# A change to a kernel

A Trainium2 kernel in raw Bass. Each change is traced through the code before it is run; then its result is given, and at the end why.

## The inputs

From the reference program:

~~~python
kernel_name = 'mk_flamingo_gated_d1_seqx_r2_4315b5'
~~~

The reference program's inputs, by name, type and shape:

~~~text
x: float32 [2, 2048, 512]
ctx_1024: float32 [2, 154, 512]
g_xattn: float32 [1]
g_ffn: float32 [1]
L0_xattn_W_kv: float32 [512, 1024]
L0_xattn_b_kv: float32 [1024]
L0_xattn_W_o: float32 [512, 512]
L0_xattn_b_o: float32 [512]
L0_ffn_router_w: float32 [512, 8]
L0_ffn_router_b: float32 [8]
L0_ffn_w1: float32 [8, 512, 2048]
L0_ffn_b1: float32 [8, 2048]
L0_ffn_w2: float32 [8, 2048, 512]
L0_ffn_b2: float32 [8, 512]
~~~

## The kernel

This version passes the check below. Parts that the changes do not touch are left out, as marked.

~~~python
import concourse.bass as bass
from concourse import mybir
from contextlib import ExitStack
from itertools import islice
F32 = mybir.dt.float32
F32R = mybir.dt.float32r
BF16 = mybir.dt.bfloat16
I32 = mybir.dt.int32
U32 = mybir.dt.uint32
ALU = mybir.AluOpType
ACT = mybir.ActivationFunctionType
AX = mybir.AxisListType
P = 128
B, S, D = 2, 2048, 512
KV = 154
H, DH = 16, 32
E, F, TOPK = 8, 2048, 1024
EPS = 1e-5
SCALE = DH ** -0.5
# ... lines 20 to 25 stand in the diff
TT = TB // P
BLKS = B * S // TB
NT = B * S // P
FC = F // P
BLOCKS = TOPK // TB
SLOTS = TOPK // P
# ... lines 32 to 35 left out
TRIES = (1 << DIGIT) - 1
ROUNDS = SCORE_BITS // DIGIT
UNROLL = 5
HALVES = 2
SUMS = 4
PARTS = 5
class Order:
    def __init__(self, engine, sem):
        self.engine, self.sem, self.base = engine, sem, 0
    def mark(self, instruction):
        instruction.then_inc(self.sem, 1)
        self.base = self.base + 1
    def settled(self):
        self.engine.wait_ge(self.sem, self.base)
    def settled_before(self, met, value):
        self.engine.compute_val(self.base)
        self.engine.wait_ge(met, value)
# ... lines 53 to 58 stand in the diff
    engine.wait_ge(*met)
    for semaphore, value in others:
        engine.wait_ge(semaphore, value)
def attention_block(nc, io, keep):
    with ExitStack() as ctx:
        def sb(name, shape, dt=F32):
            return ctx.enter_context(nc.sbuf_tensor(name, shape, dt))
        def ps(name, shape):
            return ctx.enter_context(nc.psum_tensor(name, shape, F32))
        def sem(name):
            return ctx.enter_context(nc.semaphore(name))
# ... lines 70 to 95 stand in the diff
        rbb = sb("router_b", [P, E])
        gate = sb("attn_gate", [P, 1])
        tg = sb("attn_tanh", [P, 1])
        ones = sb("ones_row", [1, KV])
        neghalf = sb("neg_half", [P, TT])
        eps = sb("eps", [P, TT])
        stats = sb("bn_stats", [P, 2, TT, 6])
        mv = sb("mean_var", [P, 2, TT, 2])
        ve = sb("var_eps", [P, 2, TT])
# ... lines 105 to 110 stand in the diff
        cx = val[:, :, :].rearrange("p (b z) d -> p b z d", b=B)
# ... lines 112 to 120 stand in the diff
        ptr = ps("p_transposed", [P, 512])
        pw = ps("p_out", [P, 512])
        po_t = po[:, :, 0:2 * HC * VW].rearrange("p u (t j w) -> p u t j w", t=2, j=HC)
        router_out = pw[:, 0:TT * E]
        s_ctx, s_wo, s_small = sem("ctx_in"), sem("wo_in"), sem("small_in")
        s_wkv = [sem(f"wkv_in{k}") for k in range(DC)]
        s_x = sem("x_loaded")
# ... lines 128 to 136 stand in the diff
        wo_hi_done, tanh_done, bo_done = sem("wo_hi_done"), sem("tanh_done"), sem("bo_done")
        mv1_ready, mv2_ready = sem("mv1_ready"), sem("mv2_ready")
        rstd1_ready, rstd2_ready = sem("rstd1_ready"), sem("rstd2_ready")
        xn_ready, xb_ready, xn2_ready = sem("xn_ready"), sem("xb_ready"), sem("xn2_ready")
        q_full, q_hi, q_free = sem("queries_T_full"), sem("queries_hi_done"), sem("queries_T_free")
# ... lines 142 to 144 left out
        m_ready, m_full, mt_ready = sem("max_staged_ready"), sem("max_T_full"), sem("max_T_ready")
        l_full, l_free = sem("logits_full"), sem("logits_free")
        o_full, o_free = sem("values_full"), sem("values_free")
        w_full, w_free = sem("out_full"), sem("out_free")
        r_full, r_free = sem("router_full"), sem("router_free")
        NL = HC + 1
        BU = TT * DC * 2
        xr = io["x"].rearrange("b s d -> (b s) d")
        outr = io["out"].rearrange("b s d -> (b s) d")
        xn2_d = io["xn2_d"]
# ... lines 155 to 175 stand in the diff
            b_kv_dram = io["bkv"].rearrange("(o h z d) -> z o h d", o=1, z=2, d=DH)
            with nc.allow_non_contiguous_dma(reason="small rows, once"):
# ... lines 178 to 212 stand in the diff
            store(BLKS - 2, BLKS // B - 1, 0)
# ... lines 214 to 241 stand in the diff
                order.settled()
                pool.tensor_tensor(rstd[:, ln, :], ve[:, ln, :], neghalf[:, :], ALU.pow).then_inc(rstd_ready, 1)
# ... lines 244 to 265 stand in the diff
            start = order.base
            with pool.Fori(0, TURNS) as i:
                order.base = i * (2 * B) + start
                for g, j, b in steps(i):
                    inverse_deviation(g + 1, 0, mv1_ready, rstd1_ready)
                    residual(g + 1, j + b, 1 - b)
                    inverse_deviation(g, 1, mv2_ready, rstd2_ready)
            order.base = start + TURNS * 2 * B
# ... lines 274 to 282 stand in the diff
            act.wait_ge(ctx_pad_ready, 1)
            for b in range(B):
# ... lines 285 to 288 left out
                act.activation(ct[:, b, :, P:2 * P].rearrange("p k (j n) -> p k j n", j=HC)[:, :, :, 0:KR],
                               rest.unsqueeze(2).broadcast_to([P, DC, HC, KR]), ACT.Copy).then_inc(ctx_T_ready, 1)
            for k in range(DC):
                act.wait_ge(s_wkv[k], 16)
                act.activation(wk[:, k, :].rearrange("p (h d) -> p h d", d=DH), wkv[:, k, :, 0, :],
                               ACT.Copy).then_inc(wk_ready, 1)
            act.sem_inc(l_free, 2)
# ... lines 296 to 308 stand in the diff
            def normed(g, t):
# ... lines 310 to 346 stand in the diff
        def _(dve):
            order = Order(dve, dve_order)
# ... lines 349 to 366 stand in the diff
                dve.tensor_copy(vm[:, b, :, 0:DH], main[:, :].rearrange("p (h d) -> p h d", d=DH))
                for j in range(HC):
                    kr = slice(j * DH, j * DH + KR)
# ... lines 370 to 376 stand in the diff
                order.settled_before(s_small, 16 * SMALL)
# ... lines 378 to 391 stand in the diff
                    dve.wait_ge(b_full, g * BU + n + 1)
                    dve.tensor_reduce(mx[:, n // (2 * DC), h:h + 2], pb[:, n % 2, 0:2 * KV].rearrange("p (j n) -> p j n", j=2),
                                      AX.X, ALU.max).then_inc(b_free, 1)
            def stage_maxima(g):
                dve.wait_ge(b_free, (g + 1) * BU + 2)
                order.mark(dve.tensor_copy(mst[:, :, 0:H], mx[:, :, :]))
                order.settled()
                dve.tensor_tensor(mst[:, :, 32:32 + H], mx[:, :, :], mst[:, :, 0:H].bitcast(F32),
                                  ALU.subtract).then_inc(m_ready, 1)
            def values(g, c, u):
                dve.wait_ge(o_full, g * (DC * 2) + c * 2 + u + 1)
                order.mark(dve.reciprocal(rc[:, u, :, :], po_t[:, u, :, :, DH]))
                order.settled()
                dve.tensor_tensor(
                    val[:, 2 * u:2 * u + 2, c * P:(c + 1) * P].rearrange("p t (j d) -> p t j d", d=DH),
                    po_t[:, u, :, :, 0:DH], rc[:, u, :, :].unsqueeze(3).broadcast_to([P, 2, HC, DH]),
                    ALU.mult).then_inc(o_free, 1)
            def values_low(g, c):
# ... lines 410 to 417 stand in the diff
            def result_stats(g, b, t):
                dve.wait_ge(w_free, g * TT + t + 1)
# ... lines 420 to 426 stand in the diff
            def router(g, j, b):
                dve.wait_ge(r_full, g + 1)
                order.mark(dve.tensor_tensor(logits[:, bass.ds(j * TT + b * (S // P), TT), :],
                                             router_out.rearrange("p (t e) -> p t e", e=E),
                                             rbb[:, :].unsqueeze(1).broadcast_to([P, TT, E]), ALU.add))
                order.settled()
                dve.sem_inc(r_free, 1)
            def step(g, j, b, first=False, last=False):
                n = iter(range(0, BU))
                nxt = g + 1
                def some(count):
                    if not last:
                        maxima(nxt, list(islice(n, count)))
# ... lines 440 to 492 stand in the diff
            with dve.Fori(0, TURNS) as i:
# ... lines 494 to 501 left out
        def _(pe):
# ... lines 503 to 523 left out
            def context_values_of(b, beside=lambda: None):
                for z in range(2):
                    out = context_values[b][z]
                    for k in range(DC):
                        pe.matmul(out[:, :], ct[:, b, k, z * P:(z + 1) * P], wkv[:, k, :, 1, :], start=k == 0, stop=False)
                        beside()
# ... lines 530 to 569 stand in the diff
                    t, c, u = n // (2 * DC), n // 2 % DC, n % 2
# ... lines 571 to 577 stand in the diff
                for t in range(TT):
                    done = pe.transpose(ptr[0:MR, t * P:(t + 1) * P], mst[:, t, :].bitcast(F32), ident[:, :])
                done.then_inc(m_full, 1)
            def values_T(g, c):
                pe.wait_ge(o_free, g * (DC * 2) + c * 2 + 4)
                if c in (1, 2):
                    pe.wait_ge(v_free, g * DC + c)
                for t in range(TT):
                    done = pe.transpose(values_in_T[c][:, t * P:(t + 1) * P], val[:, t, c * P:(c + 1) * P], ident[:, :])
                done.then_inc(v_full, 1)
            def project(g, t, beside=lambda: None):
# ... lines 589 to 592 left out
                tok, out = slice(t * P, (t + 1) * P), out_tile[t]
                for c in range(DC):
                    if t == 0:
                        pe.wait_ge(v_free, g * DC + c + 1)
# ... lines 597 to 602 stand in the diff
                pe.wait_ge(xn2_ready, g * TT + t + 1)
                if t == TT - 1:
                    pe.wait_ge(x_free, g * TT + 1)
                for c in range(DC):
                    done = pe.transpose(normed_T[t][:, c * P:(c + 1) * P], xn2[:, t, c * P:(c + 1) * P], ident[:, :])
                done.then_inc(x_full, 1)
            def router(g, t):
# ... lines 610 to 615 left out
                if t == TT - 1:
                    done.then_inc(r_full, 1)
            def step(g, b, first=False, last=False):
                n = iter(range(0, BU))
                nxt = g + 1
# ... lines 621 to 668 stand in the diff
                max_logits(0, 0, list(islice(ns, 1)))
            keys_of(1, beside)
# ... lines 671 to 680 stand in the diff
            step(BLKS - 1, 1, last=True)
# ... lines 682 to 686 left out
def experts_block(nc, io, keep):
    with ExitStack() as ctx:
        def sb(name, shape, dt=F32):
            return ctx.enter_context(nc.sbuf_tensor(name, shape, dt))
        def ps(name, shape):
            return ctx.enter_context(nc.psum_tensor(name, shape, F32))
        def sem(name):
            return ctx.enter_context(nc.semaphore(name))
        ident, logits = keep["ident"], keep["logits"]
# ... lines 696 to 714 left out
        before = sb("before", [P, P], BF16)
# ... lines 716 to 723 left out
        gate = sb("ffn_gate", [P, 1])
        tg = sb("ffn_tanh", [P, 1])
        thr = sb("threshold_bits", [P, E], I32)
        cnt = sb("count", [P, E])
# ... lines 728 to 746 left out
        py = ps("p_results", [P, TT, 512])
        ptr = ps("p_tokens_T", [P, 512])
        pc = ps("p_counts", [P, 512])
        ex_te, scores_te = (v.rearrange("p e t -> p (e t)").rearrange("p (t e) -> p t e", e=E) for v in (ex, rest))
        s_small = sem("small_in2")
# ... lines 752 to 756 left out
        consts_ready, b1_full, b1_done, tanh_done = sem("consts_ready2"), sem("b1_full"), sem("b1_done"), sem("tanh_done2")
# ... lines 758 to 764 left out
        up_done, relu_done, lo_done, down_done = sem("up_done"), sem("relu_done"), sem("hidden_lo_done"), sem("down_done")
# ... lines 766 to 782 left out
            def load(e, c):
                waits(sp, (s_small, 32), (w_lo, e * FC + c + 1))
                slot = c % RING
                sp.dma_start(raw[:, slot, 0:D].rearrange("p (k f) -> p k f", k=DC),
                             w1r[bass.ds(e * D, D), c * P:(c + 1) * P].rearrange("(k p) f -> p k f", p=P))\
                    .then_inc(s_raw[slot], 16)
                sp.dma_start(raw[:, slot, D:2 * D], w2r[bass.ds(e * F + c * P, P), :]).then_inc(s_raw[slot], 16)
# ... lines 790 to 914 left out
        def _(dve):
# ... lines 916 to 1077 left out
            order.base = start + ORDERED * (E - 1)
# ... lines 1079 to 1084 stand in the diff
            flat_mask = mask.rearrange("p m e t -> p (m e t)")
            with pe.Fori(0, ROUNDS // UNROLL) as i:
                for k in range(UNROLL):
# ... lines 1088 to 1093 left out
                    done.then_inc(counted, 1)
            pe.wait_ge(mask_ready, HALVES * ROUNDS + 2)
            pe.matmul(pc[:, :], ones[:, :], flat_mask, start=True, stop=True).then_inc(counted, 1)
            pe.matmul(ptr[:, 0:E * NT], before[:, :], flat_mask[:, E * NT:2 * E * NT], start=True, stop=True).then_inc(counted, 1)
            pe.wait_ge(mask_ready, HALVES * ROUNDS + 3)
# ... lines 1099 to 1105 stand in the diff
                    pe.wait_ge(carried_ready, e + 1)
                for t in range(NT // 2):
                    tile = half * (NT // 2) + t
                    done = pe.matmul(pc[:, 0:PARTS * SLOTS], onehot_p[:, t, :],
# ... lines 1110 to 1167 left out
def build(nc, io):
    with ExitStack() as ctx:
        keep = {"ident": ctx.enter_context(nc.sbuf_tensor("identity", [P, P], F32)),
                "logits": ctx.enter_context(nc.sbuf_tensor("router_logits", [P, NT, E], F32))}
        io["xn2_d"] = nc.dram_tensor("normed_rows", [B * S, D], F32).ap()
# ... lines 1173 to 1177 left out
def kernel(**inputs):
# ... lines 1179 to 1182 left out
    arrays, io = {}, {}
    for short, name in _INS.items():
        a = np.ascontiguousarray(inputs[name])
        arrays[f"in_{short}"] = a
        io[short] = nc.dram_tensor(f"in_{short}", a.shape, mybir.dt.from_np(a.dtype), kind="ExternalInput").ap()
# ... lines 1188 to 1191 left out
~~~

## The check

Each version is built for the chip and then run in the instruction-level simulator with its race detector on. The run must end, and the outputs must be finite and agree with the reference within bounds. A version can fail by a data race, a semaphore race, a deadlock, NaN or inf, wrong values, a read of memory that it has not written, or a refusal by the build. The simulator fills memory that was never written with NaN and refuses most reads of bytes that still belong to an earlier tile.

## Change 1, to the kernel above

~~~diff
--- before.py
+++ after.py
@@ -20,6 +20,7 @@
 DC = D // P
 HC = P // DH
 KR = KV - P
+STACK = 3 * DH + 2
 MR = 32 + H
 VW = DH + 1
 TB = 512
@@ -53,6 +54,8 @@
         self.engine.wait_ge(self.sem, self.base)
 def is_zero(count):
     return isinstance(count, int) and count == 0
+def is_one(count):
+    return isinstance(count, int) and count == 1
 def waits(engine, met, *others):
     for _, value in others:
         engine.compute_val(value)
@@ -70,26 +73,22 @@
         ident, logits = keep["ident"], keep["logits"]
         xin = sb("x_in", [P, TT, D])
         x = sb("x_block", [P, B, TT, D])
-        xn = sb("x_normed", [P, TT, D])
         xn2 = sb("x_normed2", [P, TT, D])
-        qh = sb("q_hi", [P, B, DC, TB], F32R)
-        ql = sb("q_lo", [P, B, DC, TB], F32R)
+        qh = sb("q_hi", [P, DC, TB], F32R)
+        ql = sb("q_lo", [P, DC, TB], F32R)
+        qs = sb("q_stack", [P, H, TB], F32R)
+        ks = sb("k_stack", [P, B, H, P], F32R)
+        kr = sb("k_rest_stack", [P, B, H, P], F32R)
         pt = sb("probs", [P, 2, HC + 1, TB])
-        val = sb("values", [P, TT, D])
         vh = sb("values_hi", [P, DC, TB], F32R)
         vl = sb("values_lo", [P, DC, TB], F32R)
         woh = sb("wo_hi", [P, DC, D], F32R)
         wol = sb("wo_lo", [P, DC, D], F32R)
         kh = sb("k_hi", [P, B, DC, HC, KV], F32R)
-        kl = sb("k_lo", [P, B, DC, HC, P], F32R)
-        khr = sb("k_rest_hi", [P, B, DC, HC, DH], F32R)
-        klr = sb("k_rest_lo", [P, B, DC, HC, DH], F32R)
         vm = sb("v_main", [P, B, H, VW])
         vr = sb("v_rest", [P, B, DC, HC, VW])
-        selm = sb("minus_head", [P, H, P], F32R)
-        selr = sb("minus_head_rest", [P, DC, HC, DH], F32R)
         mst = sb("max_staged", [P, TT, MR], F32R)
-        mt = sb("max_T", [P, B, TB], F32R)
+        mt = sb("max_T", [P, TB], F32R)
         x2t = sb("x2_T", [P, 2, DC, P])
         tgbo = sb("gated_b_o", [P, D])
         rw = sb("router_w", [P, DC, E])
@@ -105,6 +104,7 @@
         rstd = sb("rstd", [P, 2, TT])
         mx = sb("max_logit", [P, TT, H])
         rc = sb("recip_sum", [P, 2, 2, HC])
+        val = xn2
         pt_flat = pt[:, :, :, :].rearrange("p a b n -> p (a b n)")
         wkv = pt_flat[:, 0:DC * 2 * D].rearrange("p (k h z d) -> p k h z d", k=DC, z=2, d=DH)
         b_kv = pt_flat[0:1, DC * 2 * D:(DC + 1) * 2 * D].rearrange("p (z n) -> p z n", z=2)
@@ -112,9 +112,8 @@
         wk = val
         ct = x[:, 1, :, :].rearrange("p (b k) n -> p b (k n)", b=B).rearrange(
             "p b (k n) -> p b k n", n=2 * P)
-        wo_raw = x[:, 0, :, :]
-        sel_raw = xn2[:, :, :].rearrange("p t (u n) -> p (t u) n", n=P)
-        selr_raw = x2t[:, 0, :, :].rearrange("p c (j r) -> p c j r", j=HC)
+        wo_raw = val
+        kc_hi, kc_lo = ([v[:, :, b * 2 * P:b * 2 * P + KV] for b in range(B)] for v in (vh, vl))
         pb = ps("p_max", [P, 2, 512])
         pl = ps("p_logits", [P, 2, 512])
         po = ps("p_values", [P, 2, 512])
@@ -128,9 +127,11 @@
         s_x1st = [sem(f"x1_stored{b}") for b in range(B)]
         s_xn2st = sem("xn2_stored")
         pool_order, dve_order = sem("pool_order"), sem("dve_order")
-        consts_ready, sel_ready, sel_split = sem("consts_ready"), sem("sel_ready"), sem("sel_split")
+        consts_ready, stacks_ready = sem("consts_ready"), sem("stack_constants_ready")
+        s_keys = [sem(f"keys_stacked{b}") for b in range(B)]
+        s_qa, s_qb, s_m = sem("queries_stacked"), sem("last_queries_stacked"), sem("maxima_stacked")
         ctx_pad_ready = sem("ctx_pad_ready")
-        zeroed, low_zeroed = sem("zeroed"), sem("low_parts_zeroed")
+        zeroed = sem("zeroed")
         ctx_T_full, ctx_T_ready, wk_ready = sem("ctx_T_full"), sem("ctx_T_ready"), sem("wk_ready")
         k_full, kh_ready, kl_ready = sem("keys_full"), sem("keys_hi_ready"), sem("keys_lo_ready")
         kv_full, v_ready, wol_ready = sem("context_values_full"), sem("context_values_ready"), sem("wo_lo_ready")
@@ -155,21 +156,25 @@
         block = ctx.enter_context(nc.Block())
         def rows(dram, j, b):
             return dram[bass.ds(j * TB + b * S, TB), :].rearrange("(t p) d -> p t d", p=P)
+        def by_chunk(heads):
+            return heads.rearrange("p (c j) n -> p c j n", j=HC)
         def steps(i):
             return [(i * B + 1 + k, i + (1 + k) // B, (1 + k) % B) for k in range(B)]
+        STACKED_KEYS = 16 * 2 * 3 * HC
+        STACKED = 16 * 3 * HC
         SMALL = 6
         TURNS = (BLKS - 2) // B
-        MAX_OUT_TILES = 2
+        MAX_BY_QUERIES = 3
+        TILES_AFTER = ((0, 1), (2,), (3, 4), ())
         ctx_T = (pb, po)
         keys_T = [v[:, :, :].rearrange("p u (c n) -> p (u c) n", c=2) for v in (pl, po)]
         context_values = ((po[:, 0], po[:, 1]), (pw, ptr))
-        queries_T = (ptr, pb[:, 0], pb[:, 1], ptr)
+        queries_T = (ptr, pw, ptr, pw)
         normed_T = (ptr, pb[:, 0], pb[:, 1], ptr)
         values_in_T = (ptr, ptr, ptr, pl[:, 1])
         out_tile = (pw, po[:, 0], po[:, 1], pw)
         @block.sync
         def _(sp):
-            sp.sem_inc(s_xn2st, 16)
             for b in range(B):
                 sp.dma_start(cx[:, b, 0, :], io["ctx"][b, 0:P, :]).then_inc(s_ctx, 16)
                 sp.dma_start(cx[0:KR, b, 1, :], io["ctx"][b, P:KV, :]).then_inc(s_ctx, 16)
@@ -178,35 +183,63 @@
                 for z in range(2):
                     sp.dma_start(b_kv[:, z, :].rearrange("p (h d) -> p h d", d=DH), b_kv_dram[z]).then_inc(s_small, 16)
                 sp.dma_start(gate[:, :], io["g_attn"].rearrange("(o n) -> o n", o=1).broadcast_to([P, 1])).then_inc(s_small, 16)
+                sp.dma_start(tgbo[:, :], io["bo"].rearrange("(o n) -> o n", o=1).broadcast_to([P, D])).then_inc(s_small, 16)
             for k in range(DC):
                 sp.dma_start(wkv[:, k, :, :, :].rearrange("p h z d -> p (h z d)"),
                              io["wkv"][k * P:(k + 1) * P, :]).then_inc(s_wkv[k], 16)
             sp.dma_start(xin[:, :, :], rows(xr, 0, 0)).then_inc(s_x, 16)
             with nc.allow_non_contiguous_dma(reason="small rows, once"):
                 sp.dma_start(rbb[:, :], io["rb"].rearrange("(o n) -> o n", o=1).broadcast_to([P, E])).then_inc(s_small, 16)
-                sp.dma_start(tgbo[:, :], io["bo"].rearrange("(o n) -> o n", o=1).broadcast_to([P, D])).then_inc(s_small, 16)
             sp.dma_start(rw[:, :, :], io["rw"].rearrange("(k p) n -> p k n", p=P)).then_inc(s_small, 16)
-            sp.dma_start(wo_raw, io["wo"].rearrange("(k p) n -> p k n", p=P)).then_inc(s_wo, 16)
-            sp.wait_ge(xb_ready, 1)
-            sp.dma_start(xin[:, :, :], rows(xr, 0, 1)).then_inc(s_x, 16)
-            sp.wait_ge(xb_ready, 2)
-            sp.dma_start(xin[:, :, :], rows(xr, 1, 0)).then_inc(s_x, 16)
             def store(g, j, b):
                 waits(sp, (s_ctx, 16 * 2 * B), (w_free, (g + 1) * TT))
                 sp.dma_start(rows(outr, j, b), x[:, b, :, :]).then_inc(s_x1st[b], 16)
                 waits(sp, (s_ctx, 16 * 2 * B), (xn2_ready, (g + 1) * TT))
                 sp.dma_start(rows(xn2_d, j, b), xn2[:, :, :]).then_inc(s_xn2st, 16)
+            def stack_keys(b):
+                sp.wait_ge(stacks_ready, 2)
+                sp.wait_ge(kh_ready, b * (1 + HC) + 1)
+                sp.wait_ge(kl_ready, b + 1)
+                for part, keys in enumerate((kc_hi[b], kc_hi[b], kc_lo[b])):
+                    for j in range(HC):
+                        heads = keys[j * DH:(j + 1) * DH, :, :].bitcast(F32)
+                        at = slice(part * DH, (part + 1) * DH)
+                        sp.dma_start(by_chunk(ks[:, b, :, :].bitcast(F32))[at, :, j, :], heads[:, :, 0:P]).then_inc(s_keys[b], 16)
+                        sp.dma_start(by_chunk(kr[:, b, :, :].bitcast(F32))[at, :, j, j * DH:j * DH + KR],
+                                     heads[:, :, P:KV]).then_inc(s_keys[b], 16)
+            def stack_queries(g, chunks, stacked, used):
+                for part, queries in enumerate((qh, ql, qh)):
+                    for j in range(HC):
+                        waits(sp, (s_ctx, 16 * 2 * B), (q_free, (g + 1) * TT), *used)
+                        sp.dma_start(by_chunk(qs[:, :, :].bitcast(F32))[part * DH:(part + 1) * DH, chunks, j, :],
+                                     queries[j * DH:(j + 1) * DH, chunks, :].bitcast(F32)).then_inc(stacked, 16)
+            def stack_maxima(g):
+                for part, rows_of in enumerate((slice(0, H), slice(32, 32 + H))):
+                    waits(sp, (s_ctx, 16 * 2 * B), (mt_ready, g + 1))
+                    sp.dma_start(qs[3 * DH + part:3 * DH + part + 1, :, :].bitcast(F32), mt[rows_of, :].bitcast(F32)).then_inc(s_m, 16)
+            def load(g, j, b):
+                waits(sp, (s_ctx, 16 * 2 * B), (q_free, g * TT))
+                sp.dma_start(xin[:, :, :], rows(xr, j, b)).then_inc(s_x, 16)
+            def step(g, j, b, last=False):
+                tiles = g * (DC * NL)
+                stack_queries(g + 1, slice(0, DC - 1), s_qa, [(l_full, tiles + (DC - 1) * NL)])
+                if not last:
+                    load(g + 2, j + 1, b)
+                stack_queries(g + 1, slice(DC - 1, DC), s_qb, [(l_full, tiles + DC * NL)])
+                stack_maxima(g + 1)
+            stack_keys(0)
+            stack_queries(0, slice(0, DC - 1), s_qa, [])
+            stack_queries(0, slice(DC - 1, DC), s_qb, [])
+            load(1, 0, 1)
+            sp.wait_ge(k_full, B)
+            sp.dma_start(wo_raw[:, :, :], io["wo"].rearrange("(k p) n -> p k n", p=P)).then_inc(s_wo, 16)
+            stack_keys(1)
+            stack_maxima(0)
+            step(0, 0, 0)
             def turn(i, last):
                 for g, j, b in steps(i):
-                    for v in (g * TT, g + 2, j * TB, (j * TB + b * S) * D):
-                        sp.compute_val(v)
-                for g, j, b in steps(i):
-                    before = (g - 1, j + b - 1, 1 - b)
-                    store(*before)
-                    if last and b == 0:
-                        continue
-                    waits(sp, (s_ctx, 16 * 2 * B), (xb_ready, g + 2))
-                    sp.dma_start(xin[:, :, :], rows(xr, j + 1, b)).then_inc(s_x, 16)
+                    store(g - 1, j + b - 1, 1 - b)
+                    step(g, j, b, last=last and b == 0)
             with sp.Fori(0, TURNS - 1) as i:
                 turn(i, False)
             turn(TURNS - 1, True)
@@ -214,28 +247,18 @@
             store(BLKS - 1, BLKS // B - 1, 1)
             for b in range(B):
                 sp.wait_ge(s_x1st[b], 16 * (BLKS // B))
-            sp.wait_ge(s_xn2st, 16 * BLKS + 16)
+            sp.wait_ge(s_xn2st, 16 * BLKS)
         @block.gpsimd
         def _(pool):
             order = Order(pool, pool_order)
             order.mark(pool.memset(ident[:, :], 0.0))
             pool.memset(ones[:, :], 1.0).then_inc(consts_ready, 1)
-            order.mark(pool.memset(sel_raw, 0.0))
-            order.mark(pool.memset(selr_raw, 0.0))
             order.settled()
             pool.affine_select(out=ident[:, :], in_=ident[:, :], compare_op=ALU.not_equal, fill=1.0, base=0,
                                pattern=[[-1, P]], channel_multiplier=1).then_inc(consts_ready, 1)
-            for half in range(2):
-                order.mark(pool.affine_select(out=sel_raw, in_=sel_raw, compare_op=ALU.not_equal, fill=-1.0,
-                                              base=-32 * half, pattern=[[-1, H], [0, P]], channel_multiplier=1))
-                order.mark(pool.affine_select(out=selr_raw, in_=selr_raw, compare_op=ALU.not_equal, fill=-1.0,
-                                              base=-32 * half, pattern=[[-HC, DC], [-1, HC], [0, DH]],
-                                              channel_multiplier=1))
-                order.settled()
-            order.mark(pool.memset(selr_raw[:, :, :, KR:DH], 0.0))
+            order.mark(pool.memset(neghalf[:, :], -0.5))
+            order.mark(pool.memset(eps[:, :], EPS))
             order.settled()
-            order.mark(pool.memset(eps[:, :], EPS))
-            pool.memset(neghalf[:, :], -0.5).then_inc(sel_ready, 1)
             def inverse_deviation(g, ln, mv_ready, rstd_ready):
                 pool.wait_ge(mv_ready, g + 1)
                 order.mark(pool.tensor_tensor(ve[:, ln, :], mv[:, ln, :, 1], eps[:, :], ALU.add))
@@ -244,22 +267,23 @@
             def residual(g, j, b):
                 if is_zero(g):
                     pool.wait_ge(bo_done, 1)
-                pool.wait_ge(xn_ready, (g + 1) * TT)
-                if is_zero(j):
-                    pool.wait_ge(*((wol_ready, 1) if b == 0 else (kv_full, 2 * B)))
-                else:
+                if not is_zero(j):
                     pool.wait_ge(s_x1st[b], j * 16)
                     pool.wait_ge(xn2_ready, (g - 1) * TT)
+                elif b == 1:
+                    pool.wait_ge(kv_full, 2 * B)
                 pool.tensor_tensor(x[:, b, :, :], xin[:, :, :],
                                    tgbo[:, :].unsqueeze(1).broadcast_to([P, TT, D]), ALU.add).then_inc(xb_ready, 1)
+            inverse_deviation(0, 0, mv1_ready, rstd1_ready)
+            residual(0, 0, 0)
+            kr_minus = kr[3 * DH:STACK, :, :, :].bitcast(F32).rearrange("p b (c j) n -> p b c j n", j=HC)
+            pool.wait_ge(zeroed, B + 1)
+            for j in range(HC):
+                order.mark(pool.memset(kr_minus[:, 0, :, j, j * DH:j * DH + KR], -1.0))
+                order.mark(pool.memset(kr_minus[:, 1, :, j, j * DH:j * DH + KR], -1.0))
             order.settled()
-            pool.wait_ge(sel_ready, 1)
-            inverse_deviation(0, 0, mv1_ready, rstd1_ready)
-            pool.memset(kl[:, 0, :, :, :].bitcast(F32), 0.0).then_inc(low_zeroed, 1)
-            pool.memset(khr[:, :, :, :, :].bitcast(F32), 0.0).then_inc(low_zeroed, 1)
-            pool.memset(klr[:, :, :, :, :].bitcast(F32), 0.0).then_inc(low_zeroed, 1)
-            pool.memset(kl[:, 1, :, :, :].bitcast(F32), 0.0).then_inc(low_zeroed, 1)
-            residual(0, 0, 0)
+            pool.sem_inc(stacks_ready, 1)
+            pool.memset(ks[3 * DH:STACK, :, :, :].bitcast(F32), -1.0).then_inc(stacks_ready, 1)
             inverse_deviation(1, 0, mv1_ready, rstd1_ready)
             residual(1, 0, 1)
             inverse_deviation(0, 1, mv2_ready, rstd2_ready)
@@ -274,9 +298,12 @@
             inverse_deviation(BLKS - 1, 1, mv2_ready, rstd2_ready)
         @block.scalar
         def _(act):
+            act.wait_ge(s_small, 16 * SMALL)
+            act.activation(tg[:, :], gate[:, :], ACT.Tanh).then_inc(tanh_done, 1)
             def keys_high(b):
                 act.wait_ge(zeroed, b + 1)
                 act.wait_ge(k_full, b + 1)
+                act.activation(kc_hi[b], keys_T[b][:, :, 0:KV], ACT.Copy).then_inc(kh_ready, 1)
                 for j in range(HC):
                     hr = slice(j * DH, (j + 1) * DH)
                     act.activation(kh[hr, b, :, j, :], keys_T[b][hr, :, 0:KV], ACT.Copy).then_inc(kh_ready, 1)
@@ -296,13 +323,13 @@
             def weights(g, c, s):
                 act.wait_ge(l_full, g * (DC * NL) + c * NL + s + 1)
                 act.activation(pt[:, c % 2, s, :], pl[:, (c * NL + s) % 2, :], ACT.Exp, scale=SCALE).then_inc(l_free, 1)
-            def queries_high(g, b, t):
+            def queries_high(g, t):
                 act.wait_ge(q_full, g * TT + t + 1)
-                act.activation(qh[:, b, :, t * P:(t + 1) * P],
+                act.activation(qh[:, :, t * P:(t + 1) * P],
                                queries_T[t][:, :].rearrange("p (c n) -> p c n", c=DC), ACT.Copy).then_inc(q_hi, 1)
-            def maxima(g, b):
+            def maxima(g):
                 act.wait_ge(m_full, g + 1)
-                act.activation(mt[0:MR, b, :], ptr[0:MR, :], ACT.Copy).then_inc(mt_ready, 1)
+                act.activation(mt[0:MR, :], ptr[0:MR, :], ACT.Copy).then_inc(mt_ready, 1)
             def values_high(g, c):
                 act.wait_ge(v_full, g * DC + c + 1)
                 act.activation(vh[:, c, :], values_in_T[c][:, :], ACT.Copy).then_inc(v_hi, 1)
@@ -310,37 +337,37 @@
                 act.wait_ge(x_full, g * TT + t + 1)
                 act.activation(x2t[:, t % 2, :, :], normed_T[t][:, :].rearrange("p (c n) -> p c n", c=DC),
                                ACT.Copy).then_inc(x_free, 1)
-            def step(g, b, first=False, last=False):
+            def step(g, first=False, last=False):
+                for s in range(NL):
+                    if s < TT and not first:
+                        normed(g - 1, s)
+                    weights(g, 0, s)
                 for c in range(DC):
-                    for s in range(NL):
-                        if c == 1 and s < TT and not first:
-                            normed(g - 1, s)
-                        if c == 2 and s < TT and not last:
-                            queries_high(g + 1, 1 - b, s)
-                        weights(g, c, s)
-                    if c == 2:
-                        values_high(g, 0)
-                for c in range(1, DC):
-                    values_high(g, c)
+                    for k in range(TT):
+                        if c + 1 < DC:
+                            for s in TILES_AFTER[k]:
+                                weights(g, c + 1, s)
+                        if c == 1 and not last:
+                            queries_high(g + 1, k)
+                    if c:
+                        if first and c == 1:
+                            act.wait_ge(s_keys[1], STACKED_KEYS)
+                        values_high(g, c - 1)
+                values_high(g, DC - 1)
                 if not last:
-                    maxima(g + 1, 1 - b)
+                    maxima(g + 1)
             keys_high(0)
             for t in range(TT):
-                queries_high(0, 0, t)
-            act.wait_ge(s_small, 16 * SMALL)
-            act.activation(tg[:, :], gate[:, :], ACT.Tanh).then_inc(tanh_done, 1)
-            act.wait_ge(sel_ready, 1)
-            act.activation(selm[:, :, :], sel_raw, ACT.Copy).then_inc(sel_split, 1)
-            act.activation(selr[:, :, :, :], selr_raw, ACT.Copy).then_inc(sel_split, 1)
+                queries_high(0, t)
+            keys_high(1)
             act.wait_ge(s_wo, 16)
-            act.activation(woh[:, :, :], wo_raw, ACT.Copy).then_inc(wo_hi_done, 1)
-            keys_high(1)
-            maxima(0, 0)
-            step(0, 0, first=True)
+            act.activation(woh[:, :, :], wo_raw[:, :, :], ACT.Copy).then_inc(wo_hi_done, 1)
+            maxima(0)
+            step(0, first=True)
             with act.Fori(0, TURNS) as i:
                 for g, j, b in steps(i):
-                    step(g, b)
-            step(BLKS - 1, 1, last=True)
+                    step(g)
+            step(BLKS - 1, last=True)
             for t in range(TT):
                 normed(BLKS - 1, t)
         @block.vector
@@ -349,18 +376,14 @@
             dve.memset(ct[:, :, :, P:2 * P], 0.0).then_inc(ctx_pad_ready, 1)
             dve.memset(kh[:, 0, :, :, :].bitcast(F32), 0.0).then_inc(zeroed, 1)
             dve.memset(mst[:, :, :].bitcast(F32), 0.0)
+            dve.wait_ge(tanh_done, 1)
+            dve.tensor_scalar(tgbo[:, :], tgbo[:, :], tg[:, 0:1], None, ALU.mult).then_inc(bo_done, 1)
             dve.sem_inc(b_free, 2)
             dve.sem_inc(o_free, 2)
             def keys_low(b):
-                dve.wait_ge(kh_ready, (b + 1) * HC)
-                dve.wait_ge(low_zeroed, 3 + b)
-                for j in range(HC):
-                    hr = slice(j * DH, (j + 1) * DH)
-                    hi = kh[hr, b, :, j, :].bitcast(F32)
-                    dve.tensor_tensor(kl[hr, b, :, j, :], keys_T[b][hr, :, 0:P], hi[:, :, 0:P], ALU.subtract)
-                    dve.tensor_copy(khr[hr, b, :, j, 0:KR], hi[:, :, P:KV])
-                    done = dve.tensor_tensor(klr[hr, b, :, j, 0:KR], keys_T[b][hr, :, P:KV], hi[:, :, P:KV], ALU.subtract)
-                done.then_inc(kl_ready, 1)
+                dve.wait_ge(kh_ready, b * (1 + HC) + 1)
+                dve.tensor_tensor(kc_lo[b], keys_T[b][:, :, 0:KV], kc_hi[b].bitcast(F32),
+                                  ALU.subtract).then_inc(kl_ready, 1)
             def context_values_out(b):
                 dve.wait_ge(kv_full, 2 * b + 2)
                 main, rest = context_values[b]
@@ -370,7 +393,7 @@
                     done = dve.tensor_copy(vr[kr, b, :, j, 0:DH],
                                            rest[kr, :].rearrange("p (c j d) -> p c j d", j=HC, d=DH)[:, :, j, :])
                 done.then_inc(v_ready, 1)
-            def norm_queries(g):
+            def query_stats(g):
                 dve.wait_ge(s_x, g * 16 + 16)
                 for t in range(TT):
                     order.mark(dve.bn_stats(stats[:, 0, t, :], xin[:, t, :]))
@@ -378,14 +401,16 @@
                 for t in range(TT):
                     done = dve.bn_aggr(mv[:, 0, t, :], stats[:, 0, t, :])
                 done.then_inc(mv1_ready, 1)
+            def norm_queries(g):
                 dve.wait_ge(rstd1_ready, g + 1)
+                dve.wait_ge(xb_ready, g + 1)
                 for t in range(TT):
-                    dve.tensor_scalar(xn[:, t, :], xin[:, t, :], mv[:, 0, t, 0:1], rstd[:, 0, t:t + 1],
+                    dve.tensor_scalar(xin[:, t, :], xin[:, t, :], mv[:, 0, t, 0:1], rstd[:, 0, t:t + 1],
                                       ALU.subtract, ALU.mult).then_inc(xn_ready, 1)
-            def queries_low(g, b, t):
+            def queries_low(g, t):
                 dve.wait_ge(q_hi, g * TT + t + 1)
-                dve.tensor_tensor(ql[:, b, :, t * P:(t + 1) * P], queries_T[t][:, :].rearrange("p (c n) -> p c n", c=DC),
-                                  qh[:, b, :, t * P:(t + 1) * P].bitcast(F32), ALU.subtract).then_inc(q_free, 1)
+                dve.tensor_tensor(ql[:, :, t * P:(t + 1) * P], queries_T[t][:, :].rearrange("p (c n) -> p c n", c=DC),
+                                  qh[:, :, t * P:(t + 1) * P].bitcast(F32), ALU.subtract).then_inc(q_free, 1)
             def maxima(g, ns):
                 for n in ns:
                     h = n * 2 % H
@@ -410,8 +435,6 @@
                 dve.wait_ge(v_hi, g * DC + c + 1)
                 dve.tensor_tensor(vl[:, c, :], values_in_T[c][:, :], vh[:, c, :].bitcast(F32), ALU.subtract).then_inc(v_free, 1)
             def residual(g, b, t):
-                if t == 0:
-                    dve.wait_ge(xb_ready, g + 1)
                 dve.wait_ge(w_full, g * TT + t + 1)
                 dve.scalar_tensor_tensor(x[:, b, t, :], out_tile[t][:, :], tg[:, 0:1], x[:, b, t, :],
                                          ALU.mult, ALU.add).then_inc(w_free, 1)
@@ -420,7 +443,6 @@
                 order.mark(dve.bn_stats(stats[:, 1, t, :], x[:, b, t, :]))
             def norm_result(g, b):
                 dve.wait_ge(rstd2_ready, g + 1)
-                dve.wait_ge(s_xn2st, g * 16 + 16)
                 for t in range(TT):
                     dve.tensor_scalar(xn2[:, t, :], x[:, b, t, :], mv[:, 1, t, 0:1], rstd[:, 1, t:t + 1],
                                       ALU.subtract, ALU.mult).then_inc(xn2_ready, 1)
@@ -440,53 +462,64 @@
                 if not first:
                     norm_result(g - 1, 1 - b)
                 if not last:
-                    norm_queries(nxt)
+                    query_stats(nxt)
                 if not first:
                     router(g - 1, j + b - 1, 1 - b)
+                    dve.wait_ge(s_xn2st, g * 16)
                 values(g, 0, 0)
                 values(g, 0, 1)
                 if not last:
-                    for t in range(TT):
-                        queries_low(nxt, 1 - b, t)
+                    norm_queries(nxt)
                 for c in range(1, DC):
-                    for u in range(2):
-                        some(2)
-                        values(g, c, u)
+                    for k in range(TT):
+                        if c > 1:
+                            some(1)
+                        if k % 2:
+                            values(g, c, k // 2)
+                        if c == 1 and not last:
+                            queries_low(nxt, k)
+                            if k >= 2:
+                                some(MAX_BY_QUERIES)
+                        if c == 2:
+                            some(len(TILES_AFTER[k]))
+                        if c == 3:
+                            some(1)
+                    if c == 2:
+                        some(1)
                     values_low(g, c - 1)
-                    some(2 * NL if c == 1 else 1)
                 values_low(g, DC - 1)
+                some(2 * DC)
+                if not last:
+                    stage_maxima(nxt)
                 for t in range(TT):
-                    if t < MAX_OUT_TILES:
-                        some(DC)
-                    if t == MAX_OUT_TILES and not last:
-                        stage_maxima(nxt)
                     residual(g, b, t)
                     result_stats(g, b, t)
                 order.settled_before(s_small, 16 * SMALL)
                 for t in range(TT):
                     done = dve.bn_aggr(mv[:, 1, t, :], stats[:, 1, t, :])
                 done.then_inc(mv2_ready, 1)
+            query_stats(0)
             norm_queries(0)
+            dve.memset(kh[:, 1, :, :, :].bitcast(F32), 0.0).then_inc(zeroed, 1)
+            dve.memset(kr[0:STACK, :, :, :].bitcast(F32), 0.0).then_inc(zeroed, 1)
+            keys_low(0)
             order.mark(dve.memset(vr[:, :, :, :, :], 0.0))
             dve.memset(vm[:, :, :, DH:VW], 1.0)
             order.settled()
             for j in range(HC):
                 order.mark(dve.memset(vr[j * DH:j * DH + KR, :, :, j, DH:VW], 1.0))
-            dve.memset(kh[:, 1, :, :, :].bitcast(F32), 0.0).then_inc(zeroed, 1)
-            keys_low(0)
             context_values_out(0)
             for t in range(TT):
-                queries_low(0, 0, t)
-            maxima(0, range(BU))
+                queries_low(0, t)
+            beside_keys = DC * (DC + 1)
+            maxima(0, range(beside_keys))
+            keys_low(1)
+            maxima(0, range(beside_keys, BU))
             context_values_out(1)
             stage_maxima(0)
             dve.wait_ge(wo_hi_done, 1)
             dve.wait_ge(s_wo, 16)
-            dve.tensor_tensor(wol[:, :, :], wo_raw, woh[:, :, :].bitcast(F32), ALU.subtract).then_inc(wol_ready, 1)
-            dve.wait_ge(tanh_done, 1)
-            dve.wait_ge(s_small, 16 * SMALL)
-            dve.tensor_scalar(tgbo[:, :], tgbo[:, :], tg[:, 0:1], None, ALU.mult).then_inc(bo_done, 1)
-            keys_low(1)
+            dve.tensor_tensor(wol[:, :, :], wo_raw[:, :, :], woh[:, :, :].bitcast(F32), ALU.subtract).then_inc(wol_ready, 1)
             step(0, 0, 0, first=True)
             start = order.base
             MARKS = B * (TT + 2 * DC + 1 + TT + 1)
@@ -530,40 +563,42 @@
                     done = pe.matmul(out[:, :], ones[:, 0:P], b_kv[:, 1, :], start=False, stop=True)
                     beside()
                     done.then_inc(kv_full, 1)
-            def logits_of(g, b, c, s, beside=lambda: None):
+            def logits_of(g, b, c, s):
                 n = c * NL + s
                 pe.wait_ge(l_free, g * (DC * NL) + n + 1)
                 if s < HC:
-                    khs, kls, sel = kh[:, b, c, s, 0:P], kl[:, b, c, s, :], selm[0:MR, c * HC + s, :]
+                    h = c * HC + s
+                    done = pe.matmul(pl[:, n % 2, :], ks[0:STACK, b, h, :], qs[0:STACK, h, :], start=True, stop=True)
                 else:
-                    khs, kls, sel = (w.rearrange("p j r -> p (j r)") for w in (
-                        khr[:, b, c, :, :], klr[:, b, c, :, :], selr[0:MR, c, :, :]))
-                pe.matmul(pl[:, n % 2, :], khs, qh[:, b, c, :], start=True, stop=False)
-                pe.matmul(pl[:, n % 2, :], khs, ql[:, b, c, :], start=False, stop=False)
-                beside()
-                pe.matmul(pl[:, n % 2, :], kls, qh[:, b, c, :], start=False, stop=False)
-                pe.matmul(pl[:, n % 2, :], sel, mt[0:MR, b, :], start=False, stop=True).then_inc(l_full, 1)
-                beside()
-            def values_of(g, b, c, u, beside=lambda: None):
-                pe.wait_ge(l_free, g * (DC * NL) + (c + 1) * NL + 2)
-                pe.wait_ge(o_free, g * (DC * 2) + c * 2 + u + 1)
-                for t2 in range(2):
-                    tok = slice((2 * u + t2) * P, (2 * u + t2 + 1) * P)
-                    base = t2 * HC * VW
                     for j in range(HC):
-                        pe.matmul(po[:, u, base + j * VW:base + (j + 1) * VW],
-                                  pt[:, c % 2, j, tok], vm[:, b, c * HC + j, :], start=j == 0, stop=False)
-                        if j == 1:
-                            beside()
-                    done = pe.matmul(po[:, u, base:base + HC * VW], pt[:, c % 2, HC, tok],
-                                     vr[:, b, c, :, :].rearrange("p j w -> p (j w)"), start=False, stop=True)
-                done.then_inc(o_full, 1)
+                        h = c * HC + j
+                        done = pe.matmul(pl[:, n % 2, :], kr[0:STACK, b, h, :], qs[0:STACK, h, :],
+                                         start=j == 0, stop=j == HC - 1)
+                done.then_inc(l_full, 1)
+            def values_of(g, b, c, k, beside=lambda: None):
+                u, t2 = divmod(k, 2)
+                if k == 0:
+                    pe.wait_ge(l_free, g * (DC * NL) + (c + 1) * NL + 2)
+                if t2 == 0:
+                    pe.wait_ge(o_free, g * (DC * 2) + c * 2 + u + 1)
+                tok, base = slice(k * P, (k + 1) * P), t2 * HC * VW
+                for j in range(HC):
+                    pe.matmul(po[:, u, base + j * VW:base + (j + 1) * VW],
+                              pt[:, c % 2, j, tok], vm[:, b, c * HC + j, :], start=j == 0, stop=False)
+                    if j == 1:
+                        beside()
+                done = pe.matmul(po[:, u, base:base + HC * VW], pt[:, c % 2, HC, tok],
+                                 vr[:, b, c, :, :].rearrange("p j w -> p (j w)"), start=False, stop=True)
+                if t2 == 1:
+                    done.then_inc(o_full, 1)
             def queries(g, t):
                 pe.wait_ge(xn_ready, g * TT + t + 1)
-                if t == TT - 1:
-                    pe.wait_ge(q_free, g * TT + 1)
+                if t == 1 and not is_zero(g) and not is_one(g):
+                    pe.wait_ge(r_free, g - 1)
+                if t > 1:
+                    pe.wait_ge(q_free, g * TT + t - 1)
                 for c in range(DC):
-                    done = pe.transpose(queries_T[t][:, c * P:(c + 1) * P], xn[:, t, c * P:(c + 1) * P], ident[:, :])
+                    done = pe.transpose(queries_T[t][:, c * P:(c + 1) * P], xin[:, t, c * P:(c + 1) * P], ident[:, :])
                 done.then_inc(q_full, 1)
             def max_logits(g, b, ns):
                 for n in ns:
@@ -571,7 +606,7 @@
                     if c == 0 and u == 0:
                         pe.wait_ge(q_hi, g * TT + t + 1)
                     pe.wait_ge(b_free, g * BU + n + 1)
-                    pe.matmul(pb[:, u, 0:2 * KV], qh[:, b, c, t * P:(t + 1) * P],
+                    pe.matmul(pb[:, u, 0:2 * KV], qh[:, c, t * P:(t + 1) * P],
                               kh[:, b, c, 2 * u:2 * u + 2, 0:KV], start=True, stop=True).then_inc(b_full, 1)
             def maxima(g):
                 waits(pe, (consts_ready, 1), (m_ready, g + 1))
@@ -597,6 +632,7 @@
                     pe.matmul(out[:, :], vh[:, c, tok], woh[:, c, :], start=c == 0, stop=False)
                     pe.matmul(out[:, :], vh[:, c, tok], wol[:, c, :], start=False, stop=False)
                     beside()
+                    beside()
                     done = pe.matmul(out[:, :], vl[:, c, tok], woh[:, c, :], start=False, stop=c == DC - 1)
                 done.then_inc(w_full, 1)
             def normed(g, t):
@@ -621,48 +657,56 @@
                 def beside():
                     if not last:
                         max_logits(nxt, 1 - b, list(islice(n, 1)))
-                pe.wait_ge(mt_ready, g + 1)
-                for s in range(NL):
-                    logits_of(g, b, 0, s)
+                def some(count):
+                    for _ in range(count):
+                        beside()
+                def nothing():
+                    pass
+                pe.wait_ge(s_qa, g * STACKED + STACKED)
+                pe.wait_ge(s_qb, g * STACKED + STACKED)
+                pe.wait_ge(s_m, g * (16 * 2) + 16 * 2)
                 for s in range(NL):
                     if s < TT and not first:
                         normed(g - 1, s)
-                    logits_of(g, b, 1, s)
-                    if s < TT and not first:
-                        router(g - 1, s)
+                    logits_of(g, b, 0, s)
+                    if s == TT - 1:
+                        continue
+                    if not first:
+                        router(g - 1, min(s, TT - 1))
                 if first:
                     pe.wait_ge(kl_ready, B)
-                for u in range(2):
-                    values_of(g, b, 0, u)
-                for s in range(NL):
-                    if s < TT and not last:
-                        queries(nxt, s)
-                    logits_of(g, b, 2, s)
-                if not last:
-                    pe.wait_ge(q_free, (nxt + 1) * TT)
-                for c in range(1, DC):
-                    for u in range(2):
-                        values_of(g, b, c, u, beside)
-                    values_T(g, c - 1)
-                    if c > 1:
+                    pe.wait_ge(kh_ready, B * (1 + HC))
+                for c in range(DC):
+                    for k in range(TT):
+                        values_of(g, b, c, k, beside if c > 1 else nothing)
+                        if c + 1 < DC:
+                            for s in TILES_AFTER[k]:
+                                logits_of(g, b, c + 1, s)
+                                if c == 2:
+                                    beside()
+                        if c == 1 and not last:
+                            queries(nxt, k)
+                            if k >= 2:
+                                some(MAX_BY_QUERIES)
+                        if c == 3:
+                            beside()
+                    if c == 2:
                         beside()
-                    if c == 1:
-                        for s in range(NL):
-                            logits_of(g, b, 3, s, beside)
+                    if c == 1 and not last:
+                        pe.wait_ge(q_free, (nxt + 1) * TT)
+                    if c:
+                        values_T(g, c - 1)
                 values_T(g, DC - 1)
                 for t in range(TT):
-                    if t < MAX_OUT_TILES:
-                        project(g, t, beside)
-                    else:
-                        project(g, t)
-                    if t == MAX_OUT_TILES and not last:
+                    project(g, t, beside if t == 0 else nothing)
+                    if t == 1 and not last:
                         maxima(nxt)
             keys_of(0)
             context_values_of(0)
             for t in range(TT):
                 queries(0, t)
             pe.wait_ge(q_free, TT)
-            pe.wait_ge(kh_ready, HC)
+            pe.wait_ge(kh_ready, 1 + HC)
             pe.wait_ge(v_ready, 1)
             ns = iter(range(BU))
             def beside():
@@ -671,10 +715,10 @@
             context_values_of(1, beside)
             max_logits(0, 0, ns)
             pe.wait_ge(v_ready, 2)
-            pe.wait_ge(sel_split, 2)
-            pe.wait_ge(kl_ready, 1)
             maxima(0)
+            pe.wait_ge(s_keys[0], STACKED_KEYS)
             step(0, 0, first=True)
+            pe.wait_ge(s_keys[1], STACKED_KEYS)
             with pe.Fori(0, TURNS) as i:
                 for g, j, b in steps(i):
                     step(g, b)
@@ -1079,6 +1123,7 @@
             expert(E - 1, True)
         @block.tensor
         def _(pe):
+            pe.sem_inc(down_done, 1)
             pe.wait_ge(s_small, 32)
             pe.transpose(pc[:, 0:E * FC], b1_rows, ident[:, :]).then_inc(b1_full, 1)
             pe.wait_ge(b1_done, 1)
@@ -1099,7 +1144,6 @@
             pe.matmul(pc[:, 0:E * NT], ones[:, :], flat_mask[:, 0:E * NT], start=True, stop=True)
             pe.matmul(ptr[:, 0:E * NT], before[:, :], flat_mask[:, 0:E * NT], start=True, stop=True).then_inc(counted, 1)
             pe.sem_inc(tok_full, 2)
-            pe.sem_inc(down_done, 1)
             def compaction(e, half):
                 pe.wait_ge(oh_ready, e * 2 + half + 1)
                 if half == 0:
~~~

### Trace

1. Hunks in order.
- Constants: `STACK = 3 * DH + 2` = 98; helper `is_one`.
- Buffers: `xn`, `kl`, `khr`, `klr`, `selm`, `selr` go; `qs`, `ks`, `kr` come; `qh`, `ql`, `mt` lose the B axis.
- Aliases: `val = xn2`, `wo_raw = val`, `kc_hi`/`kc_lo` inside `vh`/`vl`.
- Semaphores: `stacks_ready`, `s_keys`, `s_qa`, `s_qb`, `s_m`.
- `queries_T` becomes `(ptr, pw, ptr, pw)`; `STACKED_KEYS` = 384, `STACKED` = 192.
- Sync: stacking DMAs, reordered loads, `s_xn2st` loses its first 16.
- GpSimd: memsets of -1 into `kr` and `ks`, fewer `residual` waits.
- Scalar, Vector, Tensor: steps reordered; `norm_queries` works in place on `xin`; `logits_of` reads the stacks.
- Experts: `pe.sem_inc(down_done, 1)` moves to the block's start.

2. Shapes. DC = 4, HC = 4, KR = 26, TT = 4, BLKS = 8, NL = 5, TURNS = 3, BU = 32.

3. SBUF bytes per partition. `xin` 8192, `x` 16384, `xn2` 8192, `qh` and `ql` 16384, `qs` 32768, `ks` 16384, `kr` 16384, `pt` 20480, `vh`, `vl`, `woh`, `wol` 32768, `kh` 19712, `vm` 4224, `vr` 4224, `mst` 768, `mt` 2048, `x2t` 4096, `tgbo` 2048, `ident` 512, `logits` 1024: 206592. The small ones: `rw` 128, `rbb` 32, `gate` and `tg` 8, `ones` 616, `neghalf` and `eps` 32, `stats` 192, `mv` 64, `ve` and `rstd` 64, `mx` 256, `rc` 64: 1456. The total is 208048. The Trainium skill, "SBUF — State Buffer", gives about 208 KiB usable, so about 4,800 remain for padding. It fits.

4. The name `kr`. Does the new tile clash with an existing name? The vector block holds, unchanged:
`for j in range(HC):` / `kr = slice(j * DH, j * DH + KR)`.
That line is indented inside `def context_values_out(b)`, so `kr` is local to that nested function, without `nonlocal`. The new `dve.memset(kr[0:STACK, ...])` stands in `def _(dve)`, which never assigns `kr` in the printed lines and resolves it to the tile. No clash.

5. Queue counts `s_qa` and `s_qb`. `stack_queries` issues 3 parts × 4 heads = 12 DMAs per call, 192 per call on either semaphore, matching `g * STACKED + STACKED`. `stack_keys` issues 3 × 4 × 2 = 24 DMAs, 384. Can DMAs of block g+1 fill the count of block g? Those on `s_qa` wait for `l_full` ≥ g·20+15, reached only after the tensor engine passed its wait for block g. `s_qb` needs g·20+20. `s_m` for g+1 needs `mt_ready` ≥ g+2, from the end of step g. All three close.

6. Sync order in the prologue. `stack_keys(0)` waits `stacks_ready` ≥ 2; GpSimd needs `zeroed` ≥ 3, given after `norm_queries(0)`, which needs `xb_ready` ≥ 1, from `residual(0,0,0)`, which needs `bo_done`, from `tanh_done`, from `s_small` ≥ 96. Six small DMAs (two `b_kv`, `gate`, `tgbo`, `rbb`, `rw`) precede any sync wait. `load(1,0,1)` waits `q_free` ≥ 4, after the transposes of `xin`. No cycle here.

7. `wo_raw = val = xn2`, also `cx` and `wk`. The `wo` DMA waits `k_full` ≥ 2, after `keys_of(1)` has read `wk`. Readers `woh` and `wol` wait on `s_wo`. `values(0,0,0)` then writes `val` after the vector `wol` subtraction on the same engine, with a settled `reciprocal` between them; `wo_hi_done` orders the scalar read. Closed by `order.settled()`.

8. `val` against `xn2` in steady state. `values(g)` writes over `xn2` of block g-1. The store is covered by `dve.wait_ge(s_xn2st, g * 16)`. The tensor reads in `normed(g-1)` precede `values_of(g,b,0,1)`, whose `o_full` gates the write. In reverse, `norm_result(g-1)` lost `s_xn2st`; the previous step's wait covers the older store, and `values_T(g-1)` reads precede `w_full`, which `residual` waited for. Sync: `store(g-1)` waits `xn2_ready` ≥ 4g, produced at the head of vector step g, before which sync issued `stack_maxima(g)`. No cycle.

9. `kc_hi` in `vh`. `values_high(0,0)` waits `s_keys[1]` ≥ 384; `s_keys[0]` was met by the tensor engine before `v_full`. `values_low` follows through `v_hi`. The `keys_T[1]` bank pair `po` is read by scalar and vector: `keys_low` waits `kh_ready` ≥ b·5+1 only.

10. That wait followed through. `keys_high(b)` issues the `kc_hi` copy, increment 1, then four more activations reading `keys_T[b][hr, :, 0:KV]`, increments 2 to 5. `keys_low(0)` now waits for 1 and reads `keys_T[0][:, :, 0:KV]` on all 128 partitions, both banks of `pl`. The old wait was `(b + 1) * HC`, all scalar reads done, so the passing code kept the two apart. Now nothing orders the vector read against the four later scalar reads of the same banks and quadrants. The Trainium skill, "PSUM — Partial Sum Buffer", states that two engines on one bank × quadrant collide, a scalar read with a vector read included. The same holds for b = 1 with value 6 against increments 7 to 10 on `po`. This is an unordered PSUM bank access on every schedule, met in the prologue.

11. `po` in the prologue beyond that. `keys_of(1)` writes `po` after `v_ready` ≥ 1; `values_of(0,...)` waits `kl_ready` ≥ 2 and `kh_ready` ≥ 10. Both close.

12. Count of `max_logits` per step. Tensor: c=1 gives 6; c=2 gives 4 + 5 + 1 = 10; c=3 gives 4 + 4 = 8; `project(g,0)` gives 8, a sum of 32. Vector: 6; 4 + 5 + 1 = 10; 8; `some(8)`: 32. The counts agree with BU. At k = 2, three `max_logits` cover n = 0..2, all t = 0, with `q_hi` met.

13. `pw` and `ptr` under `queries`. t = 1 writes `pw` after `r_free` ≥ g-1: for nxt = 2 this is 1, the vector `router(0)` done. t = 2 waits `q_free` ≥ 4g+1, freeing `ptr`; t = 3 waits 4g+2. `values_T(g,0)` into `ptr` follows the full `q_free` wait. For `queries(0,t)`, `pw` and `ptr` previously held `ctx` work whose lines are left out.

14. `qh` single-buffered. `queries_high(g+1)` overwrites `qh` after `q_full`, which follows the tensor wait on `s_qa` and `s_qb` for block g. `mt` is likewise covered through `s_m` and `m_full`. Memsets at partitions 96 and 97 start on a quadrant; rows 0..97 of `ks`, `kr`, `qs` are all written.

15. `down_done`: the waits on it are left out.

16. Forecast. Counts, space and aliases close. The one open fault is step 10: the vector subtraction in `keys_low` is unordered with the scalar copies into `kh` from the same PSUM banks. It arises before the first step, so a PSUM bank conflict is expected first.

Verdict before the run: it fails with a data race (chance of passing: 22 in 100).

### Result

The version failed with a data race.

~~~text
PsumBankConflict: PSUM bank conflict (core 0): DVE READ(p_logits) and the earlier Activation READ(p_logits) both use PSUM bank 2, partitions 0-31, and nothing orders them: the earlier instruction is Activation instruction #11 and engine DVE is only synchronized with Activation instructions through #10.
Prior Instruction I-955 : ACT Activation out=[dt.float32r@k_hi_set:[[4928, 32], [616, 4], [1, 154]]] in=[dt.float32@p_logits_set:[[1024, 32], [256, 4], [1, 154]], 0, 1, 0] func=ActivationFunctionType.Copy  update:S[keys_hi_ready]++1
Current Instruction I-1403 : DVE TensorTensor wait:S[keys_hi_ready]>=1 out=[dt.float32r@values_lo_set:[[2048, 128], [512, 4], [1, 154]]] in=[dt.float32@p_logits_set:[[1024, 128], [256, 4], [1, 154]], dt.float32@values_hi_set:[[2048, 128], [512, 4], [1, 154]]] op=AluOpType.subtract  update:S[keys_lo_ready]++1
~~~

## Trying a fix

Step 10 found it: the message's DVE wait of 1 on `keys_hi_ready` covers Activation instruction #10, while #11 reads `p_logits`, bank 2, into `k_hi`. `keys_low` must wait for all `1 + HC` increments per batch, which also mends the same slip on `po` for b = 1.

~~~diff
--- before.py
+++ after.py
@@ -382,5 +382,5 @@
             dve.sem_inc(o_free, 2)
             def keys_low(b):
-                dve.wait_ge(kh_ready, b * (1 + HC) + 1)
+                dve.wait_ge(kh_ready, (b + 1) * (1 + HC))
                 dve.tensor_tensor(kc_lo[b], keys_T[b][:, :, 0:KV], kc_hi[b].bitcast(F32),
                                   ALU.subtract).then_inc(kl_ready, 1)
~~~

The waits become 5 and 10, so every scalar read of `keys_T[b]` ends before the vector read starts. `keys_high(0)` needs one `zeroed` increment and `keys_high(1)` two, all given before `keys_low(0)`; both waits of `keys_high(b)`, `zeroed` and `k_full`, stand before its first copy, whose increment `keys_low(b)` already waited for, so neither raised wait adds a cycle. No count or buffer changes. The remaining risk is a hidden fault in the stacking DMAs, the shared `val` and `xn2` buffer, or left-out waits on `down_done` and `w_free`. Chance of passing: 75 in 100.

The patched version passed the check.

The run confirms the cause of step 10 and the one-line repair; the patched version was not run on a chip. The patch cures the fault: each `keys_low` subtraction now follows all five scalar reads of its banks. It gives up the overlap of that subtraction with the per-head copies into `kh`. The conflict on `po` for b = 1 was never reported, and no run tested its mending alone.

## Why change 1 failed

The deciding rule is in the Trainium skill, "PSUM — Partial Sum Buffer": two engines on one bank × quadrant at once collide, a read against a read included, so a wait that covers only the data needed is not enough while the other engine has a further access to that bank and quadrant that nothing orders. In the original kernel the wait `(b + 1) * HC` covered all four ScalarE reads.

On a chip an overlap raises `PSUM_COLLISION` and can give wrong read data; whether the two reads overlap in time was not run.

The trace in hindsight. Step 10 decided it; steps 3, 5 and 12 hold, and their totals recount: 208048 bytes with about 4,800 spare, 192 and 384, and 32 `max_logits` on each side. The last sentence of step 13 does not fit the printed lines: `ctx_T = (pb, po)` names other banks for the `ctx` transposes, `context_values_of(0)` uses `po`, and `context_values_of(1)`, which does use `pw` and `ptr`, is issued after `queries(0, t)`. Steps 7 and 15 rested partly on left-out lines (`keys_of`, the `down_done` waits). The patched version differs by one line, so the check accepts the space total, the `val` aliases and the moved `down_done` increment as they stand together.

To carry over. When a change adds a reader of a PSUM tile or lowers a cross-engine wait to the one increment that the data needs, list every instruction of the other engine that touches the same bank and quadrant, reads included. Each of them has to be ordered before or after the new access; the wait has to cover the last of those that are not ordered after it.
